# A change to a kernel

A Trainium2 kernel in raw Bass. Each change is traced through the code before it is run; then its result is given, and at the end why.

## The inputs

The reference program's inputs, by name, type and shape:

~~~text
L0_attn_x_bld: float32 [2, 1024, 128]
L0_attn_Wq: float32 [128, 16, 64]
L0_attn_Wkv_down: float32 [128, 32]
L0_attn_Wk_up: float32 [32, 16, 64]
L0_attn_Wv_up: float32 [32, 16, 64]
L0_attn_Wout: float32 [16, 64, 128]
L0_ffn_base_W: float32 [128, 128]
L0_ffn_base_b: float32 [128]
L0_ffn_shared_A: float32 [16, 128]
L0_ffn_shared_B: float32 [128, 16]
L0_ffn_routed_A: float32 [6, 16, 128]
L0_ffn_routed_B: float32 [6, 128, 16]
L0_ffn_router_W: float32 [6, 128]
L0_ffn_router_b: float32 [6]
L0_c: float32 [2, 128]
L0_wmod: float32 [128, 768]
L1_attn_in_proj_w: float32 [384, 128]
L1_attn_in_proj_b: float32 [384]
L1_attn_out_w: float32 [128, 128]
L1_attn_out_b: float32 [128]
L1_ffn_norm_w: float32 [128]
L1_ffn_w_macro: float32 [4, 128]
L1_ffn_w_micro: float32 [4, 2, 128]
L1_ffn_w1: float32 [8, 256, 128]
L1_ffn_w2: float32 [8, 128, 256]
L1_c: float32 [2, 128]
L1_wmod: float32 [128, 768]
~~~

## The kernel

This version passes the check below. Parts that the changes do not touch are left out, as marked.

~~~python
from contextlib import ExitStack
import numpy as np
import concourse.bass as bass
from concourse import mybir
F32 = mybir.dt.float32
F16 = mybir.dt.float16
BF16 = mybir.dt.bfloat16
ALU = mybir.AluOpType
ACT = mybir.ActivationFunctionType
AX = mybir.AxisListType
P = 128
B, L, D = 2, 1024, 128
T = B * L
NT = T // P
CH = 512
NC = T // CH
H0, C0, HD0 = 16, 32, 64
GR = 4
NG = B * H0 // GR
QB = L // P
NH, HD1, WIN, SHIFT = 8, 16, 64, 32
NGR, E1, F1 = 4, 8, 256
UP = 64.0
NEG = -1e30
LN_EPS = 1e-5
TILES = [
    (0, [(0, 0, 0), (1, 128, 512)]),
    (0, [(2, 256, 0), (3, 384, 256)]),
    (1, [(0, 0, 0), (1, 0, 512)]),
    (1, [(2, 0, 0), (3, 0, 512)]),
    (1, [(4, 0, 0), (5, 128, 512)]),
    (1, [(6, 256, 0), (7, 384, 256)]),
]
NTL = len(TILES)
MASKED = {0: 0, 1: 1, 4: 2, 5: 3}
SUB = 2 * NTL
CHUNK_END = {1: 0, 5: 1}
FILLS = [(j, i, h) for j in range(GR) for i in range(QB) for h in range(1 + (i >= 4))]
NF = len(FILLS)
SHARE = [4, 3, 6, 6, 4, 3, 4, 3, 7, 8, 0, 0]
assert sum(SHARE) == NF and len(SHARE) == SUB
TURN = SUB - 2
Q_LOTS = [(0, 1), (1, 2), (2, GR), (GR, NG)]
LATER_Q = [(n // 2, n % 2) for n in range(2, 2 * NG)]
def fills_of(k):
    return list(range(sum(SHARE[:k]), sum(SHARE[:k + 1])))
def later_q_of(k):
    return LATER_Q[2 * k:2 * k + 2]
def program(nc, a, out):
    with ExitStack() as ctx:
        def sb(name, shape, dt=F32):
            return ctx.enter_context(nc.sbuf_tensor(name, shape, dt))
        def sem(name):
            return ctx.enter_context(nc.semaphore(name))
        bank = [ctx.enter_context(nc.psum_tensor(f"bank{i}", [P, CH], F32)) for i in range(2)]
        stT = ctx.enter_context(nc.psum_tensor("stT", [P, 2, 2 * CH], F32))
        bankY = ctx.enter_context(nc.psum_tensor("bankY", [P, CH], F32))
        bankM = ctx.enter_context(nc.psum_tensor("bankM", [P, CH], F32))
        quad = [stT[:, i // 2, (i % 2) * CH:(i % 2 + 1) * CH] for i in range(4)]
        identf = sb("identf", [P, P])
        identb = sb("identb", [P, P], BF16)
        maskb = sb("maskb", [P, P], BF16)
        mean_w = sb("mean_w", [P, P])
        epsc = sb("epsc", [P, 2])
        x_rows = sb("x_rows", [P, NT, P])
        xT = sb("xT", [P, T])
        xc = sb("xc", [P, T])
        sq = sb("sq", [P, T])
        rstd = sb("rstd", [P, T])
        hT = sb("hT", [P, T])
        cT = sb("cT", [P, 2, B])
        csil = sb("csil", [P, 3, 2 * B])
        wmod = sb("wmod", [P, 2, 6 * D])
# ... lines 74 to 76 left out
        NR = R0 * (E0 + 1)
# ... lines 78 to 83 left out
        earlier = sb("earlier", [P, E0, E0])
# ... lines 85 to 88 left out
        head_of = sb("head_of", [P, NH])
        wv_eo = sb("wv_eo", [P, 2, NH // 2, 2 * HD1])
        bq_s = sb("bq_s", [P, 1])
        ga2 = sb("ga2", [P, B])
        nw = sb("nw", [P, 1])
        wrT = sb("wrT", [P, NGR + E1])
        spread = sb("spread", [104, E1, P], F16)
        attn = ExitStack()
        def sa(name, shape, dt=F32):
            return attn.enter_context(nc.sbuf_tensor(name, shape, dt))
        wqT = sa("wqT", [HD0, H0, D])
        wkT = sa("wkT", [HD0, H0, C0])
        wvT = sa("wvT", [HD0, H0, C0])
        wo = sa("wo", [HD0, H0, D])
        wkv = sa("wkv", [P, 3, C0])
        qk = sa("qk", [P, H0 * C0])
        vo = sa("vo", [P, H0 // GR, D])
        vo_now = sa("vo_now", [P, D])
        lat = sa("lat", [97, T], F16)
        latO = sa("latO", [P, NT, 2 * C0])
        q_hi0 = sa("q_hi0", [P, NG // 2, L], F16)
        q_lo0 = sa("q_lo0", [P, NG // 2, L], F16)
        q_hi = [q_hi0[:], xc[:].bitcast(F16).rearrange("p (g t) -> p g t", t=L)]
        q_lo = [q_lo0[:], sq[:].bitcast(F16).rearrange("p (g t) -> p g t", t=L)]
        q_st = sa("q_st", [97, B * H0, L], F16)
        probs = sa("probs", [P, 2, 2, 2 * CH])
        part_max = sa("part_max", [P, 2, GR, QB])
        row_max = sa("row_max", [P, GR * QB])
        neg_max = sa("neg_max", [GR * QB, P], F16)
        y_raw = x_rows[:, 0:NT // 2, :].rearrange("p (c n) d -> p c (n d)", c=2)
        ln_sum = x_rows[:, NT // 2:NT, :].rearrange("p (c n) d -> p c (n d)", c=2)
        inv_sum = sa("inv_sum", [P, 2, CH])
        y_n = sa("y_n", [P, 2, CH])
        attn.close()
        lg = sb("lg", [P, NT, 12])
        pr = sb("pr", [P, NT, 12])
        st = sb("st", [P, 6, NT, 4])
        gt = sb("gt", [P, NT, 36])
        eq = sb("eq", [P, NT, 36])
        rank = sb("rank", [P, NT, 6])
        wts = sb("wts", [P, NT, 8])
        wx = sb("wx", [P, NT, NR])
        wxT = sb("wxT", [NR, T])
        lowr = sb("lowr", [NR, 2, CH])
        ffn = sb("ffn", [P, 2, CH])
        hwin = sb("hwin", [P, 2, P])
        qw = sb("qw", [P, 2, P])
        kw = sb("kw", [P, 2, P])
        kx = sb("kx", [P, 2, 2, NH, WIN])
        vw = sb("vw", [P, 2, 2, P])
        mx = sb("mx", [P, 2, NH])
        sub = sb("sub", [P, 2, NH, WIN])
        pw = sb("pw", [P, 2, NH, WIN])
        sm = sb("sm", [P, 2, NH])
        rs = sb("rs", [P, 2, NH])
        pn = sb("pn", [P, 2, NH * WIN])
        pT = sb("pT", [P, NH // 2 * P])
        w1 = sb("w1", [P, E1 * F1])
        w2 = sb("w2", [P, E1 * F1])
        w1h = sb("w1h", [P, 2, E1 * F1], F16)
        w2h = sb("w2h", [P, 2, E1 * F1], F16)
        xnh = sb("xnh", [P, 2, T], F16)
        cT16 = sb("cT16", [104, T], F16)
        hid = sb("hid", [P, 2, 2 * CH])
        hidh = sb("hidh", [P, 2, 2, 2 * CH], F16)
        cw = sb("cw", [P, 2, CH])
        yw = sb("yw", [P, 2, CH])
        S = {n: sem(n) for n in (
            "c_loaded", "w_attn_loaded", "ident_step", "consts", "csil_step", "silu_ready", "mod_product", "mod_ready",
            "gate_step", "x_turned", "xT_ready", "qk_product", "qk_ready", "vo_product", "vo_ready", "lat_product",
            "lat_hi", "lat_ready", "latO_product", "latO_ready", "q_product", "q_hi_ready", "q_lo_ready",
            "scores_ready", "max_taken", "row_max_ready", "max_turned", "neg_max_ready", "max_placed",
            "st_ready", "exp_done", "masked", "pv_done", "y_done", "ln_done", "y_copied", "inv_ready", "y_n_ready",
            "vo_now_ready", "pool_passed", "proj_done", "x_updated", "out_turned", "out_rows", "stored")}
        x_loaded = [sem(f"x_loaded{c}") for c in range(NC)]
        q_placed = [sem(f"q_placed{i}") for i in range(len(Q_LOTS))]
        N = {n: sem("n_" + n) for n in ("mean", "centred", "squared", "var", "ln", "rstd", "scaled", "h")}
        W = {n: sem("w_" + n) for n in (
            "small_loaded", "w12_loaded", "consts_b", "logits", "logit_ready", "exp_in", "exp_out", "weights_ready",
            "wx_turned", "wxT_ready", "low_product", "low_ready", "ffn_product", "ffn_ready", "x_ffn",
            "prep", "hwin_ready", "q_product", "k_product", "v_product", "q_ready", "k_biased", "k_ready", "v_ready", "s_product", "max_ready",
            "sub_ready", "exp_ready", "sum_ready", "inv_ready", "p_ready", "p_turned", "pT_ready", "o_product",
            "o_ready", "att_product", "att_ready", "x_att",
            "w_hi", "w_lo", "dchain", "pchain")}
        E = {n: sem("e_" + n) for n in (
            "xn_scaled", "xn", "xn_hi", "xn_lo", "logits", "exp_in", "exp_out", "weights_ready", "cw_turned", "c_hi", "c_lo", "pre", "act",
            "hid_hi", "hid_lo", "y", "cb", "cw", "yw", "z")}
        x_final = sem("x_final")
        x_dram = a["x"].rearrange("b (n p) d -> p (b n) d", p=P)
        out_dram = out.rearrange("b (n p) d -> p (b n) d", p=P)
        block = ctx.enter_context(nc.Block())
        def steps(eng, body):
            body(0, 0, None, None)
            body(1, 0, 0, None)
            with eng.Fori(2, 4) as s:
                body(s, 0, 0, 0)
            body(4, 1, 0, 0)
            body(5, 1, 1, 0)
            with eng.Fori(6, 8) as s:
                body(s, 1, 1, 1)
            body(8, None, 1, 1)
            body(9, None, None, 1)
        def norm_count(k, name, v):
            if name in ("squared", "var", "ln", "rstd"):
                return NC * k + v
            return NC * min(k, 3) + (2 if name == "h" and k == 3 else 0) + v
        def loop_count(k, name, v):
            once = ("exp_in", "exp_out", "logits", "weights_ready")
            return k * (1 if name in once else NC if name in per_chunk else NC * E1) + v
        per_chunk = ("xn", "xn_hi", "xn_lo", "cw_turned", "c_hi", "c_lo")
        def need(eng, s, v):
            if not isinstance(v, int) or v > 0:
                eng.wait_ge(s, v)
        def windows(eng, body):
            body(0, True, False, False, 0)
            body(1, True, True, False, 1)
            body(2, True, True, True, 0)
            body(3, True, True, True, 1)
            with eng.Fori(2, NT // 2) as n:
                body(2 * n, True, True, True, 0)
                body(2 * n + 1, True, True, True, 1)
            body(NT, False, True, True, 0)
            body(NT + 1, False, False, True, 1)
        def experts(eng, ahead, unit):
            def chunk(c, last):
                for e in range(E1):
                    if e < E1 - 1:
                        ahead(c, e + 1)
                    elif not last:
                        ahead(c + 1, 0)
                    unit(c, e)
# ... lines 220 to 224 left out
        def shifted_pieces(c):
            b, at = c // 2, (c % 2) * CH
            if at == 0:
                return [((b + 1) * L - SHIFT, b * L, SHIFT), (b * L, b * L + SHIFT, CH - SHIFT)]
            return [(b * L + at - SHIFT, b * L + at, CH)]
        h2_count = sum(len(shifted_pieces(c)) for c in range(NC))
        oT = rstd
        z = hT
        @block.sync
        def _(sp):
# ... lines 235 to 252 left out
            for lot, (g0, g1) in enumerate(Q_LOTS):
                sp.wait_ge(S["q_hi_ready"], 2 * g1)
                sp.wait_ge(S["q_lo_ready"], 2 * g1)
                bq, g2, g3 = g0 // GR, g0 % GR, g0 % GR + g1 - g0
                for row, src in ((0, q_hi), (C0, q_lo), (2 * C0, q_hi)):
                    for j in range(GR):
                        sp.dma_start(q_st[row:row + C0, GR * g0 + j:GR * g1:GR, :],
                                     src[bq][C0 * j:C0 * j + C0, g2:g3, :]).then_inc(q_placed[lot], 16)
            def body(s, bm, be, bp):
                if bm is not None:
                    sp.wait_ge(S["neg_max_ready"], s + 1)
                    sp.dma_start(q_st[96:97, bass.ds(GR * s, GR), :].rearrange("o j (i t) -> o (j i) t", t=P),
                                 neg_max[:, :]).then_inc(S["max_placed"], 16)
# ... lines 266 to 274 left out
        def _(pool):
# ... lines 276 to 289 left out
            pool.wait_ge(S["consts"], 4)
            pool.memset(lat[96:97, :], 1.0).then_inc(S["consts"], 1)
            pool.wait_ge(S["consts"], 5)
            pool.memset(latO[:, :, C0:2 * C0], 1.0).then_inc(S["consts"], 1)
            pool.memset(part_max[:], -3e38).then_inc(S["consts"], 1)
            pool.memset(earlier[:], 1.0).then_inc(W["pchain"], 1)
            pool.memset(head_of[:], 1.0).then_inc(W["pchain"], 1)
            pool.memset(spread[:], 0.0).then_inc(W["pchain"], 1)
            pool.memset(wv_eo[:], 0.0).then_inc(W["pchain"], 1)
            pool.wait_ge(W["pchain"], 4)
            pool.affine_select(out=earlier[:], in_=earlier[:], compare_op=ALU.is_ge, fill=0.0, base=-1,
                               pattern=[[1, E0], [-1, E0]], channel_multiplier=0).then_inc(W["pchain"], 1)
            pool.affine_select(out=head_of[:], in_=head_of[:], compare_op=ALU.is_ge, fill=0.0, base=0,
                               pattern=[[-HD1, NH]], channel_multiplier=1).then_inc(W["pchain"], 1)
            pool.affine_select(out=spread[:], in_=spread[:], compare_op=ALU.not_equal, fill=1.0 / UP, base=0,
                               pattern=[[-1, E1], [0, P]], channel_multiplier=1).then_inc(W["pchain"], 1)
            pool.wait_ge(W["pchain"], 7)
            pool.affine_select(out=head_of[:], in_=head_of[:], compare_op=ALU.is_ge, fill=0.0, base=HD1 - 1,
                               pattern=[[HD1, NH]], channel_multiplier=-1).then_inc(W["pchain"], 1)
            pool.affine_select(out=spread[:], in_=spread[:], compare_op=ALU.not_equal, fill=1.0 / UP, base=-96,
                               pattern=[[-1, E1], [0, P]], channel_multiplier=1).then_inc(W["pchain"], 1)
            pool.wait_ge(W["small_loaded"], 16 * 12)
            wv = wqkv[:, 2 * D:3 * D].rearrange("p (n e k) -> p n e k", e=2, k=HD1)
            for e in range(2):
                pool.tensor_copy(wv_eo[:, e, :, e * HD1:(e + 1) * HD1], wv[:, :, e, :]).then_inc(W["pchain"], 1)
            def body(s, bm, be, bp):
                if bp is not None:
                    pool.tensor_copy(vo_now[:], vo[:, bass.ds(s - 2 - GR * bp, 1), :].rearrange("p o d -> p (o d)"))\
                        .then_inc(S["vo_now_ready"], 1)
                def normalise(c, g):
                    pool.wait_ge(S["inv_ready"], 2 * g + c + 1)
                    pool.wait_ge(S["y_copied"], 8 * g + (6 if c == 0 else 8))
                    if not (isinstance(g, int) and g == 0):
                        pool.wait_ge(S["proj_done"], 2 * (g - 1) + c + 1)
                    pool.tensor_tensor(y_n[:, c, :], y_raw[:, c, :], inv_sum[:, c, :], ALU.mult)\
                        .then_inc(S["y_n_ready"], 1)
                for k in range(SUB):
                    t = k % NTL
                    if be is not None and t in MASKED:
                        n = SUB * (s - 1) + k
                        second = TILES[t][1][1][2]
                        for x in range(2):
                            pool.wait_ge(S["exp_done"], 2 * n + x + 1)
                            pool.sem_inc(S["pool_passed"], 1)
                            tri = probs[:, k % 2, x, 0:2 * second].rearrange("p (u q) -> p u q", u=2)[:, :, 0:P]
                            pool.affine_select(out=tri, in_=tri, compare_op=ALU.is_ge, fill=0.0, base=0,
                                               pattern=[[0, 2], [1, P]], channel_multiplier=-1)\
                                .then_inc(S["masked"], 1)
                    if k == 0 and bp is not None:
                        normalise(1, s - 2)
                    if be is not None and k == NTL + 3:
                        normalise(0, s - 1)
                if bp is not None:
                    pool.wait_ge(S["proj_done"], 2 * (s - 1))
            steps(pool, body)
            pool.wait_ge(S["x_updated"], 2 * NG)
            pool.memset(wx[:, :, 0:R0], 1.0).then_inc(W["consts_b"], 1)
            pool.memset(cT16[0:96, :], 0.0).then_inc(W["consts_b"], 1)
            def window(j, first, second, third, par):
                if first:
                    need(pool, W["v_product"], j - 1)
                    pool.wait_ge(N["h"], norm_count(2, "h", h2_count))
                    pool.tensor_copy(hwin[:, par, :], hT[:, bass.ds(j * P, P)]).then_inc(W["hwin_ready"], 1)
                if second:
                    i, q = j - 1, 1 - par
                    pool.wait_ge(W["inv_ready"], i + 1)
                    need(pool, W["p_turned"], i - 1)
                    pool.tensor_tensor(pn[:, q, :].rearrange("p (h k) -> p h k", h=NH), pw[:, q],
                                       rs[:, q, :].unsqueeze(2).broadcast_to([P, NH, WIN]), ALU.mult)\
                        .then_inc(W["p_ready"], 1)
            windows(pool, window)
            for k in range(2):
                def unit(c, e):
                    u = E1 * c + e
                    pool.wait_ge(E["yw"], loop_count(k, "yw", u + 1))
                    need(pool, E["z"], loop_count(k, "z", u))
                    pool.sem_inc(S["pool_passed"], 1)
                    zc = z[:, bass.ds(c * CH, CH)]
                    pool.tensor_tensor(zc, zc, yw[:, e % 2, :], ALU.add).then_inc(E["z"], 1)
                experts(pool, lambda c, e: None, unit)
        @block.tensor
        def _(pe):
# ... lines 372 to 385 left out
            def norm(k, x_ready, centre):
                def mean(c):
                    x_ready(pe, c)
                    if c >= 2:
                        pe.wait_ge(N["centred"], norm_count(k, "centred", c - 1))
                    mm(quad[c % 2], mean_w[:], xT[:, c * CH:(c + 1) * CH], start=True, stop=True)\
                        .then_inc(N["mean"], 1)
                def var(c):
                    pe.wait_ge(N["squared"], norm_count(k, "squared", c + 1))
                    if c >= 2:
                        pe.wait_ge(N["ln"], norm_count(k, "ln", c - 1))
                    mm(quad[2 + c % 2], mean_w[:], sq[:, c * CH:(c + 1) * CH], start=True, stop=True)\
                        .then_inc(N["var"], 1)
                for i in range(NC + 1):
                    if i < NC and centre:
                        mean(i)
                    if i >= 1:
# ... lines 403 to 405 left out
            for h in range(H0):
                m = mm(bank[0][:, h * C0:(h + 1) * C0], wqT[:, h, :], wkT[:, h, :], start=True, stop=True)
            m.then_inc(S["qk_product"], 1)
            for g in range(H0 // GR):
                for j in range(GR):
                    h = GR * g + j
                    m = mm(bank[1][C0 * j:C0 * j + C0, g * D:(g + 1) * D], wvT[:, h, :], wo[:, h, :],
                           start=True, stop=True)
            m.then_inc(S["vo_product"], 1)
            pe.wait_ge(S["qk_ready"], 1)
            pe.wait_ge(S["vo_ready"], 1)
            def latents(c):
                pe.wait_ge(N["h"], norm_count(0, "h", c + 1))
                if c >= 2:
                    pe.wait_ge(S["lat_ready"], c - 1)
                mm(bank[c % 2][0:96, :], wkv[:].rearrange("p r c -> p (r c)"), hT[:, c * CH:(c + 1) * CH],
                   start=True, stop=True).then_inc(S["lat_product"], 1)
            def queries(g, c):
                n = 2 * g + c
                b = g // GR
                if n >= 4:
                    pe.wait_ge(S["q_lo_ready"], n - 3)
                mm(quad[n % 4], qk[:, (g % GR) * P:(g % GR + 1) * P],
                   hT[:, b * L + c * CH:b * L + (c + 1) * CH], start=True, stop=True).then_inc(S["q_product"], 1)
# ... lines 430 to 436 left out
            for i in range(NT):
                m = mm(bankY[:, i * C0:(i + 1) * C0], hT[:, i * P:(i + 1) * P], wkv[:, 0, :], start=True, stop=True)
            m.then_inc(S["latO_product"], 1)
            def body(s, bm, be, bp):
                first = isinstance(s, int) and s == 0
                def fill(f):
                    j, i, half = FILLS[f]
                    n = NF * s + f
                    if first and f < 2:
                        if f == 0:
                            pe.wait_ge(S["lat_ready"], NC)
                            pe.wait_ge(S["consts"], 7)
                    else:
                        pe.wait_ge(S["max_taken"], n - 1)
                    width = min(CH, (i + 1) * P - half * CH)
# ... lines 452 to 458 left out
                    m.then_inc(S["scores_ready"], 1)
                def turn_max():
                    pe.wait_ge(S["row_max_ready"], s + 1)
                    if bp is not None:
                        pe.wait_ge(S["x_updated"], 2 * (s - 1))
                    pe.transpose(bankM[0:GR * QB, 0:P], row_max[:], identf[:]).then_inc(S["max_turned"], 1)
                def scores_t(k, x):
                    n = SUB * (s - 1) + k
                    c, segs = TILES[k % NTL]
                    if k == 0 and x == 0:
                        pe.wait_ge(S["max_placed"], 16 * s)
                    if True:
                        if not (isinstance(s, int) and s == 1 and k == 0):
                            pe.wait_ge(S["exp_done"], 2 * n - 1 + x)
                        h = GR * (s - 1) + 2 * (k // NTL) + x
                        for kb, q0, at in segs:
                            m = mm(stT[:, x, at:at + CH - q0], lat[0:97, be * L + kb * P:be * L + (kb + 1) * P],
                                   q_st[0:97, bass.ds(h, 1), c * CH + q0:(c + 1) * CH].rearrange("p o t -> p (o t)"),
                                   start=True, stop=True)
                        m.then_inc(S["st_ready"], 1)
                def values(k, g, bg, part):
                    n = SUB * g + k
                    c, segs = TILES[k % NTL]
                    t = k % NTL
                    if part == 0:
                        if t in MASKED:
                            pe.wait_ge(S["masked"], 16 * g + 8 * (k // NTL) + 2 * MASKED[t] + 2)
                        else:
                            pe.wait_ge(S["exp_done"], 2 * n + 2)
                        if segs[0][0] == 0 and not (isinstance(g, int) and g == 0 and k == 0):
                            v = 4 * g + 2 * (k // NTL) + c
                            pe.wait_ge(S["y_copied"], 2 * v)
                            pe.wait_ge(S["ln_done"], 2 * v)
                    kb, q0, at = segs[part]
                    for x in range(2):
                        m = mm(bankY[64 * x:64 * x + 64, q0:CH], latO[:, bg * QB + kb, :],
                               probs[:, k % 2, x, at:at + CH - q0], start=(kb == 0), stop=(kb == 4 * c + 3))
                    if part == 1:
                        m.then_inc(S["pv_done"], 1)
                def project(c):
                    pe.wait_ge(S["y_n_ready"], 2 * (s - 2) + c + 1)
                    if c == 0:
                        pe.wait_ge(S["vo_now_ready"], s - 1)
                        if be is not None:
                            pe.wait_ge(S["neg_max_ready"], s if bm is not None else NG)
                    else:
                        pe.wait_ge(S["x_updated"], 2 * (s - 2) + 1)
                    mm(bankM[:, :], vo_now[:], y_n[:, c, :], start=True, stop=True).then_inc(S["proj_done"], 1)
                if bm is not None:
                    lots = {0: [0], 1: [1], 4: [3]}.get(s, []) if isinstance(s, int) else [2] if bm == 0 else []
                    for i in lots:
                        pe.wait_ge(q_placed[i], 16 * 3 * GR)
                if be is not None and isinstance(s, int) and s == 1:
                    pe.wait_ge(S["q_lo_ready"], 2 * NG)
                    pe.wait_ge(S["latO_ready"], 1)
                for k in range(SUB if bm is not None or be is not None else 5):
                    before = (k - 1, s - 1, be) if k else (SUB - 1, s - 2, bp)
                    if k and be is None:
                        before = None
                    if before and before[2] is None:
                        before = None
                    work = []
                    if be is not None:
                        work += [lambda: scores_t(k, 0), lambda: scores_t(k, 1)]
                    if before:
                        work += [lambda: values(*before, 0), lambda: values(*before, 1)]
                    if first:
                        work += [lambda q=q: queries(*q) for q in later_q_of(k)]
                    fl = fills_of(k) if bm is not None else []
                    done = 0
                    for n, w in enumerate(work):
# ... lines 530 to 534 left out
                    for f in fl[done:]:
                        fill(f)
                    if bp is not None and k in (2, 4):
                        project(k // 2 - 1)
                    if bm is not None and k == TURN:
                        turn_max()
            steps(pe, body)
# ... lines 542 to 548 left out
            m.then_inc(W["logits"], 1)
            lowb, outb = (bank[1], bankY), (bankM, bank[0])
            def low(c):
                if c >= 2:
                    pe.wait_ge(W["low_ready"], c - 1)
                mm(lowb[c % 2][0:NR, :], downT[:], hT[:, c * CH:(c + 1) * CH], start=True, stop=True)\
                    .then_inc(W["low_product"], 1)
# ... lines 556 to 622 left out
            for k in range(2):
# ... lines 624 to 637 left out
                def ahead(c, e):
                    u = E1 * c + e
                    need(pe, E["act"], loop_count(k, "act", u - 1))
                    for f in range(2):
                        at = e * F1 + f * P
                        for t, (wp, xp) in enumerate(((0, 0), (0, 1), (1, 0))):
                            m = mm(stT[:, e % 2, f * CH:(f + 1) * CH], w1h[:, wp, at:at + P],
                                   xnh[:, xp, bass.ds(c * CH, CH)], start=(t == 0), stop=(t == 2))
                    m.then_inc(E["pre"], 1)
                def unit(c, e):
                    u = E1 * c + e
                    need(pe, E["cw"], loop_count(k, "cw", u - 1))
                    mm((bankY, bankM)[e % 2][:], spread[:, e, :], cT16[:, bass.ds(c * CH, CH)],
                       start=True, stop=True).then_inc(E["cb"], 1)
                    pe.wait_ge(E["hid_lo"], loop_count(k, "hid_lo", u + 1))
                    need(pe, E["yw"], loop_count(k, "yw", u - 1))
                    for n, (f, wp, hp) in enumerate([(f, *q) for f in range(2) for q in ((0, 0), (0, 1), (1, 0))]):
                        at = (2 * e + f) * P
                        m = mm(bank[e % 2][:], w2h[:, wp, at:at + P], hidh[:, e % 2, hp, f * CH:(f + 1) * CH],
                               start=(n == 0), stop=(n == 5))
                    m.then_inc(E["y"], 1)
# ... lines 659 to 666 left out
        def _(act):
            A = nc.scalar.activation
# ... lines 669 to 671 left out
            for c in range(NC):
                act.wait_ge(S["x_turned"], c + 1)
                A(xT[:, c * CH:(c + 1) * CH], quad[c], ACT.Copy).then_inc(S["xT_ready"], 1)
            def norm(k, eps, centre):
                src = xc if centre else z
                for i in range(NC + 1):
                    if i < NC:
# ... lines 679 to 681 left out
                        elif k == 4:
                            act.wait_ge(N["h"], norm_count(3, "h", i + 1))
                        else:
                            act.wait_ge(E["z"], loop_count(0, "z", E1 * (i + 1)))
                        A(sq[:, cs], src[:, cs], ACT.Square).then_inc(N["squared"], 1)
                    if i >= 1:
                        cs = slice((i - 1) * CH, i * CH)
                        act.wait_ge(N["var"], norm_count(k, "var", i))
                        A(rstd[:, cs], quad[2 + (i - 1) % 2], ACT.Ln, bias=epsc[:, eps:eps + 1]).then_inc(N["ln"], 1)
                        act.wait_ge(N["ln"], norm_count(k, "ln", i))
                        A(rstd[:, cs], rstd[:, cs], ACT.Exp, scale=-0.5).then_inc(N["rstd"], 1)
            norm(0, 0, True)
            act.wait_ge(S["qk_product"], 1)
            A(qk[:], bank[0][:], ACT.Copy, scale=HD0 ** -0.5).then_inc(S["qk_ready"], 1)
            def latents(c):
                act.wait_ge(S["lat_product"], c + 1)
                A(lat[0:96, c * CH:(c + 1) * CH], bank[c % 2][0:96, :], ACT.Copy).then_inc(S["lat_hi"], 1)
            def queries(g, c):
                n = 2 * g + c
                act.wait_ge(S["q_product"], n + 1)
                A(q_hi[g // GR][:, g % GR, c * CH:(c + 1) * CH], quad[n % 4], ACT.Copy).then_inc(S["q_hi_ready"], 1)
            latents(0)
            latents(1)
            queries(0, 0)
            queries(0, 1)
            latents(2)
            latents(3)
            def body(s, bm, be, bp):
                def exps(k):
                    n = SUB * (s - 1) + k
                    c, segs = TILES[k % NTL]
                    width = segs[1][2] + CH - segs[1][1]
                    for x in range(2):
                        act.wait_ge(S["st_ready"], 2 * n + x + 1)
                        if x == 0 and not (isinstance(s, int) and s == 1 and k < 2):
                            act.wait_ge(S["pv_done"], n - 1)
                        A(probs[:, k % 2, x, 0:width], stT[:, x, 0:width], ACT.Exp).then_inc(S["exp_done"], 1)
                def logs(pair, c, g):
                    act.wait_ge(S["pv_done"], SUB * g + NTL * pair + (2 if c == 0 else NTL))
                    for x in range(2):
                        j = 2 * pair + x
                        A(ln_sum[C0 * j:C0 * j + C0, c, :], bankY[64 * x + C0:64 * x + 2 * C0, :], ACT.Ln)\
                            .then_inc(S["ln_done"], 1)
                    if pair == 1:
                        act.wait_ge(S["ln_done"], 8 * g + (6 if c == 0 else 8))
                        if not (isinstance(g, int) and g == 0):
                            act.wait_ge(S["y_n_ready"], 2 * (g - 1) + c + 1)
                        A(inv_sum[:, c, :], ln_sum[:, c, :], ACT.Exp, scale=-1.0).then_inc(S["inv_ready"], 1)
                for k in range(SUB):
                    if be is not None:
                        exps(k)
                    if k == 0 and bp is not None:
                        logs(1, 1, s - 2)
                    if be is not None:
                        if k == 2:
                            logs(0, 0, s - 1)
                        if k == NTL:
                            logs(0, 1, s - 1)
                        if k == NTL + 2:
                            logs(1, 0, s - 1)
                    if isinstance(s, int) and s == 0:
                        for q in later_q_of(k):
                            queries(*q)
                    if bm is not None and k == TURN:
                        act.wait_ge(S["max_turned"], s + 1)
                        if not (isinstance(s, int) and s == 0):
                            act.wait_ge(S["max_placed"], 16 * s)
                        A(neg_max[:], bankM[0:GR * QB, 0:P], ACT.Copy, scale=-1.0).then_inc(S["neg_max_ready"], 1)
            steps(act, body)
            norm(1, 0, True)
            act.wait_ge(W["exp_in"], 1)
            A(pr[:, :, 0:E0], lg[:, :, 0:E0], ACT.Exp).then_inc(W["exp_out"], 1)
            for c in range(NC):
                act.wait_ge(W["wx_turned"], c + 1)
                A(wxT[:, c * CH:(c + 1) * CH], quad[c][0:NR, :], ACT.Copy).then_inc(W["wxT_ready"], 1)
            outb = (bankM, bank[0])
            for c in range(NC):
# ... lines 759 to 764 left out
            def window(j, first, second, third, par):
# ... lines 766 to 773 left out
                if third:
                    n = j - 2
                    act.wait_ge(W["p_turned"], n + 1)
                    need(act, W["o_product"], n)
                    A(pT[:], quad[2][:], ACT.Copy).then_inc(W["pT_ready"], 1)
                if second:
                    i, q = j - 1, 1 - par
# ... lines 781 to 787 left out
                if first:
                    act.wait_ge(W["v_product"], j + 1)
                    need(act, W["o_product"], j - 1)
                    A(vw[:, par].rearrange("p w c -> p (w c)"), bank[1][:, 0:2 * P], ACT.Copy)\
                        .then_inc(W["v_ready"], 1)
            windows(act, window)
# ... lines 794 to 800 left out
            for dst, src in ((w1h, w1), (w2h, w2)):
                A(dst[:, 0, :], src[:], ACT.Copy, scale=UP).then_inc(W["w_hi"], 1)
            for k in range(2):
                act.preload_act_table_set("natural_log_exp_and_others")
                norm(4 + k, 1, False)
                for c in range(NC):
                    act.wait_ge(E["xn"], loop_count(k, "xn", c + 1))
                    if k:
                        act.wait_ge(E["pre"], loop_count(k - 1, "pre", NC * E1))
                    A(xnh[:, 0, c * CH:(c + 1) * CH], xc[:, c * CH:(c + 1) * CH], ACT.Copy).then_inc(E["xn_hi"], 1)
                act.wait_ge(E["exp_in"], loop_count(k, "exp_in", 1))
                A(pr[:], lg[:], ACT.Exp).then_inc(E["exp_out"], 1)
                act.wait_ge(W["consts_b"], 2)
                for c in range(NC):
                    act.wait_ge(E["cw_turned"], loop_count(k, "cw_turned", c + 1))
                    A(cT16[0:E1, c * CH:(c + 1) * CH], quad[c][0:E1, :], ACT.Copy).then_inc(E["c_hi"], 1)
                def ahead(c, e):
                    u = E1 * c + e
                    act.wait_ge(E["pre"], loop_count(k, "pre", u + 1))
                    need(act, E["hid_lo"], loop_count(k, "hid_lo", u - 1))
                    A(hid[:, e % 2, :], stT[:, e % 2, :], ACT.Silu, scale=1.0 / UP).then_inc(E["act"], 1)
                def unit(c, e):
                    u = E1 * c + e
                    act.wait_ge(E["cb"], loop_count(k, "cb", u + 1))
                    need(act, E["yw"], loop_count(k, "yw", u - 1))
                    A(cw[:, e % 2, :], (bankY, bankM)[e % 2][:], ACT.Copy).then_inc(E["cw"], 1)
                experts(act, ahead, unit)
        def add_ffn(dve, V, c):
            dve.wait_ge(W["ffn_ready"], c + 1)
            cs = slice(c * CH, (c + 1) * CH)
            V.scalar_tensor_tensor(out=xT[:, cs], in0=ffn[:, c % 2, :], scalar=mod[:, 0, 5, c // 2:c // 2 + 1],
                                   in1=xT[:, cs], op0=ALU.mult, op1=ALU.add).then_inc(W["x_ffn"], 1)
        def shifted_pieces_back(c):
            b = c // 2
            if c % 2 == 0:
                return [(b * L + SHIFT, 0, CH)]
            return [(b * L + CH + SHIFT, 0, CH - SHIFT), (b * L, CH - SHIFT, SHIFT)]
        @block.vector
        def _(dve):
            chain = [0]
            dch = S["gate_step"]
            def link(ins):
                chain[0] += 1
                ins.then_inc(dch, 1)
                dve.wait_ge(dch, chain[0])
            V = nc.vector
# ... lines 847 to 851 left out
            def centre(k):
                for c in range(NC):
                    cs = slice(c * CH, (c + 1) * CH)
                    dve.wait_ge(N["mean"], norm_count(k, "mean", c + 1))
                    V.tensor_tensor(xc[:, cs], xT[:, cs], quad[c % 2], ALU.subtract).then_inc(N["centred"], 1)
# ... lines 857 to 868 left out
            def norm(k, l, sh, sc, shifted=False):
                if k:
                    centre(k)
                for c in range(NC):
                    cs = slice(c * CH, (c + 1) * CH)
                    b = c // 2
                    dve.wait_ge(N["rstd"], norm_count(k, "rstd", c + 1))
                    V.scalar_tensor_tensor(out=xc[:, cs], in0=xc[:, cs], scalar=mod[:, l, sc, b:b + 1],
                                           in1=rstd[:, cs], op0=ALU.mult, op1=ALU.mult).then_inc(N["scaled"], 1)
                    dve.wait_ge(N["scaled"], norm_count(k, "scaled", c + 1))
                    for to, at, m in shifted_pieces(c) if shifted else [(c * CH, c * CH, CH)]:
                        V.tensor_scalar(hT[:, to:to + m], xc[:, at:at + m], mod[:, l, sh, b:b + 1], None, ALU.add)\
                            .then_inc(N["h"], 1)
            norm(0, 0, 0, 1)
            dve.wait_ge(S["vo_product"], 1)
            V.tensor_copy(vo[:].rearrange("p g d -> p (g d)"), bank[1][:]).then_inc(S["vo_ready"], 1)
            def latents(c):
                cs = slice(c * CH, (c + 1) * CH)
                dve.wait_ge(S["lat_hi"], c + 1)
                V.tensor_tensor(lat[64:96, cs], bank[c % 2][64:96, :], lat[64:96, cs], ALU.subtract)\
                    .then_inc(S["lat_ready"], 1)
            def queries(g, c):
                n = 2 * g + c
                dve.wait_ge(S["q_hi_ready"], n + 1)
                cs = slice(c * CH, (c + 1) * CH)
                V.tensor_tensor(q_lo[g // GR][:, g % GR, cs], quad[n % 4], q_hi[g // GR][:, g % GR, cs],
                                ALU.subtract).then_inc(S["q_lo_ready"], 1)
            latents(0)
            latents(1)
            queries(0, 0)
            queries(0, 1)
            latents(2)
            latents(3)
            dve.wait_ge(S["latO_product"], 1)
            V.tensor_copy(latO[:, :, 0:C0], bankY[:].rearrange("p (n c) -> p n c", c=C0)).then_inc(S["latO_ready"], 1)
            dve.wait_ge(S["consts"], 7)
            def body(s, bm, be, bp):
                def take(f):
                    j, i, half = FILLS[f]
                    width = min(CH, (i + 1) * P - half * CH)
                    dve.wait_ge(S["scores_ready"], NF * s + f + 1)
                    V.tensor_reduce(part_max[:, half, j, i:i + 1], bank[f % 2][:, 0:width], AX.X, ALU.max)\
                        .then_inc(S["max_taken"], 1)
                def copy_y(pair, c, g):
                    dve.wait_ge(S["pv_done"], SUB * g + NTL * pair + (2 if c == 0 else NTL))
                    if pair == 0 and not (isinstance(g, int) and g == 0):
                        dve.wait_ge(S["y_n_ready"], 2 * (g - 1) + c + 1)
                    for x in range(2):
                        j = 2 * pair + x
                        V.tensor_copy(y_raw[C0 * j:C0 * j + C0, c, :], bankY[64 * x:64 * x + C0, :])\
                            .then_inc(S["y_copied"], 1)
                def update(c):
                    dve.wait_ge(S["proj_done"], 2 * (s - 2) + c + 1)
                    cs = slice(bp * L + c * CH, bp * L + (c + 1) * CH)
                    V.scalar_tensor_tensor(out=xT[:, cs], in0=bankM[:, :], scalar=mod[:, 0, 2, bp:bp + 1],
                                           in1=xT[:, cs], op0=ALU.mult, op1=ALU.add).then_inc(S["x_updated"], 1)
                for k in range(SUB):
                    fl = fills_of(k) if bm is not None else []
                    for f in fl[:-1]:
                        take(f)
                    if k == 0 and bp is not None:
                        copy_y(1, 1, s - 2)
                    if be is not None:
                        if k == 2:
                            copy_y(0, 0, s - 1)
                        if k == NTL:
                            copy_y(0, 1, s - 1)
                        if k == NTL + 2:
                            copy_y(1, 0, s - 1)
                    for f in fl[-1:]:
                        take(f)
                    if isinstance(s, int) and s == 0:
                        for q in later_q_of(k):
                            queries(*q)
                    if bp is not None and k in (2, 4):
                        update(k // 2 - 1)
                    if bm is not None and k == TURN:
                        dve.wait_ge(S["max_taken"], NF * (s + 1))
                        if not (isinstance(s, int) and s == 0):
                            dve.wait_ge(S["max_turned"], s)
                        V.tensor_tensor(row_max[:].rearrange("p (j i) -> p j i", j=GR), part_max[:, 0],
                                        part_max[:, 1], ALU.max).then_inc(S["row_max_ready"], 1)
                if bp is not None:
                    dve.wait_ge(S["x_updated"], 2 * (s - 1))
            steps(dve, body)
            chain2 = [0]
            def then(ins):
                chain2[0] += 1
                ins.then_inc(W["dchain"], 1)
                dve.wait_ge(W["dchain"], chain2[0])
            def softmax_in(x, k):
                g, n = x.shape[2], x.shape[3]
                m = st[:, k, :, 0:g]
                then(V.tensor_reduce(m, x, AX.X, ALU.max))
                then(V.tensor_tensor(x, x, m.unsqueeze(3).broadcast_to([P, NT, g, n]), ALU.subtract))
            def softmax_out(x, k):
                g, n = x.shape[2], x.shape[3]
                m = st[:, k, :, 0:g]
                then(V.tensor_reduce(m, x, AX.X, ALU.add))
                then(V.reciprocal(m, m))
                then(V.tensor_tensor(x, x, m.unsqueeze(3).broadcast_to([P, NT, g, n]), ALU.mult))
# ... lines 970 to 1000 left out
            V.tensor_copy(wx[:, :, R0:NR].rearrange("p t (e r) -> p t e r", r=R0),
                          wts[:, :, 0:E0].unsqueeze(3).broadcast_to([P, NT, E0, R0])).then_inc(W["weights_ready"], 1)
            lowb = (bank[1], bankY)
            for c in range(NC):
                dve.wait_ge(W["low_product"], c + 1)
# ... lines 1006 to 1016 left out
            def window(j, first, second, third, par):
# ... lines 1018 to 1024 left out
                if second:
# ... lines 1026 to 1036 left out
                    need(dve, W["p_ready"], i - 1)
                    V.reciprocal(rs[:, q, :], sm[:, q, :]).then_inc(W["inv_ready"], 1)
            windows(dve, window)
            for c in range(NC):
# ... lines 1041 to 1051 left out
            for k in range(2):
                for c in range(NC):
                    cs = slice(c * CH, (c + 1) * CH)
                    dve.wait_ge(N["rstd"], norm_count(4 + k, "rstd", c + 1))
                    V.scalar_tensor_tensor(out=xc[:, cs], in0=z[:, cs], scalar=nw[:], in1=rstd[:, cs],
                                           op0=ALU.mult, op1=ALU.mult).then_inc(E["xn"], 1)
                for c in range(NC):
# ... lines 1059 to 1090 left out
                def ahead(c, e):
                    u = E1 * c + e
                    dve.wait_ge(E["act"], loop_count(k, "act", u + 1))
                    need(dve, E["y"], loop_count(k, "y", u - 1))
                    V.tensor_copy(hidh[:, e % 2, 0, :], hid[:, e % 2, :]).then_inc(E["hid_hi"], 1)
                    dve.wait_ge(E["hid_hi"], loop_count(k, "hid_hi", u + 1))
                    V.tensor_tensor(hidh[:, e % 2, 1, :], hid[:, e % 2, :], hidh[:, e % 2, 0, :], ALU.subtract)\
                        .then_inc(E["hid_lo"], 1)
                def unit(c, e):
                    u = E1 * c + e
                    dve.wait_ge(E["y"], loop_count(k, "y", u + 1))
                    dve.wait_ge(E["cw"], loop_count(k, "cw", u + 1))
                    need(dve, E["z"], loop_count(k, "z", u - 1))
                    V.tensor_tensor(yw[:, e % 2, :], bank[e % 2][:], cw[:, e % 2, :], ALU.mult).then_inc(E["yw"], 1)
# ... lines 1105 to 1114 left out
def kernel(**inputs):
# ... lines 1116 to 1137 left out
    for name, x in lay.items():
        x = np.ascontiguousarray(x)
        arrays[f"in_{name}"] = x
        args[name] = nc.dram_tensor(f"in_{name}", x.shape, mybir.dt.from_np(x.dtype), kind="ExternalInput").ap()
    out = nc.dram_tensor("out", (B, L, D), F32, kind="ExternalOutput").ap()
# ... lines 1143 to 1146 left out
~~~

## The check

Each version is built for the chip and then run in the instruction-level simulator with its race detector on. The run must end, and the outputs must be finite and agree with the reference within bounds. A version can fail by a data race, a semaphore race, a deadlock, NaN or inf, wrong values, a read of memory that it has not written, or a refusal by the build. The simulator fills memory that was never written with NaN and refuses most reads of bytes that still belong to an earlier tile. The race detector takes semaphore waits and drains, with what follows from them, as order. Queue order serves between TensorE's matmuls and transposes, except in the row-tile case below; on another engine it does not order a compute instruction's write after an earlier compute instruction's read, whatever the distance. It also counts as data races, when nothing orders them, two engines on one PSUM bank and 32-partition quadrant, reads included; two matmuls from different row tiles of one tiling mode into one bank and quadrant; and two Pool instructions in which different Q7 cores both read or both write the same 16 partitions, the cores being counted from each operand's start partition. A wait on an engine's compute instruction covers its earlier compute instructions. Most reads of SBUF or PSUM bytes last written under another tensor's name are refused, padding included.

## Change 1, to the kernel above

~~~diff
--- before.py
+++ after.py
@@ -37,9 +37,9 @@
 CHUNK_END = {1: 0, 5: 1}
 FILLS = [(j, i, h) for j in range(GR) for i in range(QB) for h in range(1 + (i >= 4))]
 NF = len(FILLS)
-SHARE = [4, 3, 6, 6, 4, 3, 4, 3, 7, 8, 0, 0]
+SHARE = [4, 5, 4, 6, 6, 4, 4, 5, 5, 5, 0, 0]
 assert sum(SHARE) == NF and len(SHARE) == SUB
-TURN = SUB - 2
+TURN = SUB - 3
 Q_LOTS = [(0, 1), (1, 2), (2, GR), (GR, NG)]
 LATER_Q = [(n // 2, n % 2) for n in range(2, 2 * NG)]
 def fills_of(k):
@@ -117,6 +117,7 @@
         neg_max = sa("neg_max", [GR * QB, P], F16)
         y_raw = x_rows[:, 0:NT // 2, :].rearrange("p (c n) d -> p c (n d)", c=2)
         ln_sum = x_rows[:, NT // 2:NT, :].rearrange("p (c n) d -> p c (n d)", c=2)
+        y_part = rstd[:, 0:2 * CH].rearrange("p (v t) -> p v t", v=2)
         inv_sum = sa("inv_sum", [P, 2, CH])
         y_n = sa("y_n", [P, 2, CH])
         attn.close()
@@ -158,7 +159,7 @@
             "gate_step", "x_turned", "xT_ready", "qk_product", "qk_ready", "vo_product", "vo_ready", "lat_product",
             "lat_hi", "lat_ready", "latO_product", "latO_ready", "q_product", "q_hi_ready", "q_lo_ready",
             "scores_ready", "max_taken", "row_max_ready", "max_turned", "neg_max_ready", "max_placed",
-            "st_ready", "exp_done", "masked", "pv_done", "y_done", "ln_done", "y_copied", "inv_ready", "y_n_ready",
+            "st_ready", "exp_done", "masked", "pv_done", "y_done", "ln_done", "y_copied", "y_moved", "inv_ready", "y_n_ready",
             "vo_now_ready", "pool_passed", "proj_done", "x_updated", "out_turned", "out_rows", "stored")}
         x_loaded = [sem(f"x_loaded{c}") for c in range(NC)]
         q_placed = [sem(f"q_placed{i}") for i in range(len(Q_LOTS))]
@@ -318,7 +319,7 @@
                         .then_inc(S["vo_now_ready"], 1)
                 def normalise(c, g):
                     pool.wait_ge(S["inv_ready"], 2 * g + c + 1)
-                    pool.wait_ge(S["y_copied"], 8 * g + (6 if c == 0 else 8))
+                    pool.wait_ge(S["y_moved"], 8 * g + (6 if c == 0 else 8))
                     if not (isinstance(g, int) and g == 0):
                         pool.wait_ge(S["proj_done"], 2 * (g - 1) + c + 1)
                     pool.tensor_tensor(y_n[:, c, :], y_raw[:, c, :], inv_sum[:, c, :], ALU.mult)\
@@ -487,8 +488,7 @@
                             pe.wait_ge(S["exp_done"], 2 * n + 2)
                         if segs[0][0] == 0 and not (isinstance(g, int) and g == 0 and k == 0):
                             v = 4 * g + 2 * (k // NTL) + c
-                            pe.wait_ge(S["y_copied"], 2 * v)
-                            pe.wait_ge(S["ln_done"], 2 * v)
+                            pe.wait_ge(S["y_copied"], v)
                     kb, q0, at = segs[part]
                     for x in range(2):
                         m = mm(bankY[64 * x:64 * x + 64, q0:CH], latO[:, bg * QB + kb, :],
@@ -717,10 +717,14 @@
                             act.wait_ge(S["pv_done"], n - 1)
                         A(probs[:, k % 2, x, 0:width], stT[:, x, 0:width], ACT.Exp).then_inc(S["exp_done"], 1)
                 def logs(pair, c, g):
-                    act.wait_ge(S["pv_done"], SUB * g + NTL * pair + (2 if c == 0 else NTL))
+                    act.wait_ge(S["y_copied"], 4 * g + 2 * pair + c + 1)
+                    if pair == 0 and not (isinstance(g, int) and g == 0):
+                        act.wait_ge(S["y_n_ready"], 2 * (g - 1) + c + 1)
                     for x in range(2):
                         j = 2 * pair + x
-                        A(ln_sum[C0 * j:C0 * j + C0, c, :], bankY[64 * x + C0:64 * x + 2 * C0, :], ACT.Ln)\
+                        A(y_raw[C0 * j:C0 * j + C0, c, :], y_part[64 * x:64 * x + C0, c, :], ACT.Copy)\
+                            .then_inc(S["y_moved"], 1)
+                        A(ln_sum[C0 * j:C0 * j + C0, c, :], y_part[64 * x + C0:64 * x + 2 * C0, c, :], ACT.Ln)\
                             .then_inc(S["ln_done"], 1)
                     if pair == 1:
                         act.wait_ge(S["ln_done"], 8 * g + (6 if c == 0 else 8))
@@ -910,13 +914,12 @@
                     V.tensor_reduce(part_max[:, half, j, i:i + 1], bank[f % 2][:, 0:width], AX.X, ALU.max)\
                         .then_inc(S["max_taken"], 1)
                 def copy_y(pair, c, g):
+                    v = 4 * g + 2 * pair + c
                     dve.wait_ge(S["pv_done"], SUB * g + NTL * pair + (2 if c == 0 else NTL))
-                    if pair == 0 and not (isinstance(g, int) and g == 0):
-                        dve.wait_ge(S["y_n_ready"], 2 * (g - 1) + c + 1)
-                    for x in range(2):
-                        j = 2 * pair + x
-                        V.tensor_copy(y_raw[C0 * j:C0 * j + C0, c, :], bankY[64 * x:64 * x + C0, :])\
-                            .then_inc(S["y_copied"], 1)
+                    if not (isinstance(g, int) and v < 2):
+                        dve.wait_ge(S["ln_done"], 2 * (v - 1))
+                        dve.wait_ge(S["y_moved"], 2 * (v - 1))
+                    V.tensor_copy(y_part[:, c, :], bankY[:, :]).then_inc(S["y_copied"], 1)
                 def update(c):
                     dve.wait_ge(S["proj_done"], 2 * (s - 2) + c + 1)
                     cs = slice(bp * L + c * CH, bp * L + (c + 1) * CH)
~~~

### Trace

1. The diff, hunk by hunk.
- `SHARE` is redistributed and `TURN` goes from 10 to 9. This touches `FILLS`, banks 0/1, `part_max`, `row_max`, `bankM`, `neg_max`.
- `y_part` is a new view: `rstd` columns 0..1023 as [128, 2, 512]. It needs no new space.
- One new semaphore, `y_moved`.
- Pool `normalise` waits on `y_moved`, with the old numbers.
- PE `values` waits `y_copied >= v`. Its `ln_done` wait is removed.
- ACT `logs` waits on `y_copied`, plus `y_n_ready` for pair 0. It copies `y_part` to `y_raw` and takes Ln from `y_part` instead of `bankY`.
- DVE `copy_y` makes one whole-bank copy into `y_part[:, c]`. It waits on `ln_done`/`y_moved` and drops its `y_n_ready` wait.

2. `SHARE`: 4+5+4+6+6+4+4+5+5+5 = 48, and NF = 4*(8+4) = 48, with 12 entries, so the assert holds. Fills end at k=9, which is the new TURN. On PE, `turn_max` follows `for f in fl[done:]: fill(f)`. On DVE, the takes of k=9 precede the `max_taken >= 48(s+1)` wait. No fill falls at k=10 or 11. Next step's takes overwrite `part_max` only after `scores_ready` from fills that PE issues behind its `row_max_ready` wait, so the row-max read is ordered before them.

3. Can the new shares deadlock PE against DVE? Fill n waits `max_taken >= n-1`, so the last fill of an iteration with m fills needs only take m-3 of it. DVE places all takes but the last before `copy_y`, so `copy_y` waiting for `pv_done` never starves that iteration's fills, however lines 530-534 (left out) interleave them. In step 0, PE's queries at k need `q_lo_ready` up to n-3 = 2k, which DVE supplies in its iteration k-2. No cycle there.

4. TURN=9 on ACT: it runs `exps(9)`, then waits `max_turned`. PE at k=9 issues `scores_t(9)`, `values(8)`, fills, `turn_max`. DVE before row_max needs `copy_y(1,0)` at k=8, which needs `values(7)`, issued at PE k=8. ACT's `logs(1,0)` at k=8 needs that same copy. None of these depends on ACT's k=9 turn. For `bankM`, `turn_max` waits `x_updated >= 2(s-1)`, met by `update(1)` at k=4. The next `project(0)` waits `neg_max_ready`. This chain closes.

5. First access to `y_part`. `rstd` was written by ACT in `norm(0)` and read by DVE. Queue order would not cover DVE's write after its own earlier read, but each read ends with `dve.wait_ge(N["scaled"], ...)`. ACT's writes are covered by the `N["rstd"]` wait. The bytes keep the name `rstd`, so the renamed view does not offend the tensor-name rule.

6. Counts of `copy_y`, with v = 4g+2*pair+c. For g=0: v=0 and v=1 have fresh slots and no wait; v=2 waits `ln_done`, `y_moved` >= 2; v=3 waits 4. `logs(v-2)` ends at 2(v-2)+2 = 2(v-1), which matches. In the middle, g=3, v=12 waits 22, reached by `logs(10)`. Last, v=31 waits 60, reached by `logs(29)`. With a register g the condition's `isinstance` is false, so the wait is always emitted. The register case g=0 occurs only for `copy_y(1,1,s-2)` at s=2, v=3, wait 4: right.

7. ACT waits `y_copied >= v+1`, one increment per copy: 1 for v=0, 32 for v=31. That orders both reads of `y_part[:, c]` after the whole copy. The copy reads all 128 partitions of `bankY`; are they all written? `values` writes 64 partitions for x=0 and 64 for x=1, and its kb=0 segment has q0=0, so all 512 columns are started. Yes.

8. PE reuse of `bankY`: tile t=0 or t=2 waits `y_copied >= v`, so copies 0..v-1 are finished. For g=0: k=2 waits 1, k=6 waits 2, k=8 waits 3. For g=7, k=0 waits 28. In the attention steps ACT no longer reads `bankY`, so removing the `ln_done` wait uncovers no bank conflict. After attention, PE's `bankY` use follows `project(1)`, whose `y_n_ready` chains through `y_moved` to the last `y_copied`.

9. `y_raw` has changed writer from DVE to ACT. Its memory, `x_rows`, was read by PE's turns, and ACT waited `x_turned` for all four chunks at the start. Pool reads after `y_moved >= 8g+6` or `8g+8`: v=4g+2 ends at 8g+6 and v=4g+3 at 8g+8, exact. ACT overwrites in pair 0 after `y_n_ready >= 2(g-1)+c+1`, which follows Pool's multiply of the same c; pair 1 comes after that wait in ACT's program. The wait also puts the new Ln writes after the earlier `inv_sum` Exp read of `ln_sum`, because Pool had waited `inv_ready`.

10. Does ACT's new `y_n_ready` wait make a cycle? For c=0 at k=2, `normalise(0,g-1)` ran at Pool k=9 of the preceding step. For c=1 at k=6, `normalise(1,s-2)` is at Pool k=0 of the same step. It needs `logs(1,1,s-2)`, at ACT k=0. That needs `copy_y(1,1)` at DVE k=0, then `values(11)` at PE k=0, whose mask belongs to the previous step. The new DVE waits also point back: k=2 to ACT k=8 of the previous step, k=6 to k=0, k=8 to k=2, and next k=0 to k=6. All go backwards.

11. Tail: body(9) runs `values(11)`, `copy_y(1,1,7)` and `logs(1,1,7)`. `norm(1)` on ACT then overwrites `rstd[:, 0:1024]`. ACT's own y_part reads need completion, since ACT's queue does not order that in the detector. `act.wait_ge(S["ln_done"], 8 * g + (6 if c == 0 else 8))` gives 64 at g=7, the last Ln, and covers the earlier Copies. DVE's writes precede through `y_copied` 32.

12. Legality. The DVE copy has one PSUM input and an fp32 SBUF output. ACT reads SBUF at partitions 0/32/64/96 and writes 32 rows at 32j, the quadrant moves that the old Ln and DVE's old copies made from PSUM. The Trainium skill page on ScalarE says copy is filler in every table set, so Copy between Ln and Exp needs no other set. fp32 copies lose nothing. Printed semaphore names come to fewer than the 256 on the core, of which some are reserved, so one more likely fits.

13. Weighing: no fault was followed to a failure. The riskiest new access is `y_part` lying in `rstd`, overwritten by ACT in `norm(1)`; the `ln_done >= 64` wait closes it, and `N["scaled"]` closes its start. Slot reuse closes by the 2(v-1) waits. The hidden fill interleave and partly hidden `norm` leave a small doubt. The forecast is a pass.

Verdict before the run: it passes the check (chance of passing: 90 in 100).

### Result

The version passed the check.

## Why change 1 passed

A near version failed with a data race:

~~~text
RaceCondition: Serialization hazard (Pool instruction with Q7 core 4 reading SBUF partitions 64-79 then Pool instruction with Q7 core 0 reading SBUF partitions 64-79): the earlier instruction is Pool instruction #40 and engine Pool is only synchronized with Pool instructions through #38 when the current instruction issues; two Q7 cores both reading, or both writing, the same 16 SBUF partitions at the same time can corrupt data and hang the Pool engine (seen on trn2 hardware). Make the Pool engine wait for the earlier instruction's completion before it issues the current one.
Earlier instruction:
[cut]
~~~

From that version to this one:

~~~diff
--- before.py
+++ after.py
@@ -325,15 +325,4 @@
                     pool.tensor_tensor(y_n[:, c, :], y_raw[:, c, :], inv_sum[:, c, :], ALU.mult)\
                         .then_inc(S["y_n_ready"], 1)
-                def move_y(pair, c, g):
-                    pool.wait_ge(S["y_copied"], 4 * g + 2 * pair + c + 1)
-                    if pair == 0 and not (isinstance(g, int) and g == 0):
-                        pool.wait_ge(S["y_n_ready"], 2 * (g - 1) + c + 1)
-                    pool.sem_inc(S["pool_passed"], 1)
-                    for x in range(2):
-                        j = 2 * pair + x
-                        pool.tensor_copy(y_raw[C0 * j:C0 * j + C0, c, :], y_part[64 * x:64 * x + C0, c, :])\
-                            .then_inc(S["y_moved"], 1)
-                    pool.wait_ge(S["y_moved"], 8 * g + 4 * pair + 2 * c + 2)
-                    pool.sem_inc(S["pool_passed"], 1)
                 for k in range(SUB):
                     t = k % NTL
@@ -349,13 +338,5 @@
                                 .then_inc(S["masked"], 1)
                     if k == 0 and bp is not None:
-                        move_y(1, 1, s - 2)
                         normalise(1, s - 2)
-                    if be is not None:
-                        if k == 2:
-                            move_y(0, 0, s - 1)
-                        if k == NTL:
-                            move_y(0, 1, s - 1)
-                        if k == NTL + 2:
-                            move_y(1, 0, s - 1)
                     if be is not None and k == NTL + 3:
                         normalise(0, s - 1)
@@ -738,6 +719,10 @@
                 def logs(pair, c, g):
                     act.wait_ge(S["y_copied"], 4 * g + 2 * pair + c + 1)
+                    if pair == 0 and not (isinstance(g, int) and g == 0):
+                        act.wait_ge(S["y_n_ready"], 2 * (g - 1) + c + 1)
                     for x in range(2):
                         j = 2 * pair + x
+                        A(y_raw[C0 * j:C0 * j + C0, c, :], y_part[64 * x:64 * x + C0, c, :], ACT.Copy)\
+                            .then_inc(S["y_moved"], 1)
                         A(ln_sum[C0 * j:C0 * j + C0, c, :], y_part[64 * x + C0:64 * x + 2 * C0, c, :], ACT.Ln)\
                             .then_inc(S["ln_done"], 1)
~~~

The easiest place to break was the move of `y_part` rows 64 to 95 into `y_raw`. Here ACT makes it: `A(y_raw[C0 * j:C0 * j + C0, c, :], y_part[64 * x:64 * x + C0, c, :], ACT.Copy)`, behind the `y_copied` wait and, for pair 0, the `y_n_ready` wait. ACT has no Q7 cores.

The near version made that copy on Pool. The deciding rule, from the check and the message, counts Q7 cores from each operand's start partition. With x=1 the source starts at 64, so core 0 reads partitions 64-79. A Pool instruction over all 128 partitions has core 4 read them. The message names that pair of cores: instruction #40 was not waited for, Pool being synchronized only through #38.

Instruction #40 is likely an `affine_select` mask at k=6, issued just before `move_y(0, 1, s - 1)`. In the first group its wait, `y_copied` 2, follows `pv_done` 6, which rests on `masked` 8; the two masks of k=6 make `masked` 9 and 10. The closing `y_moved` wait comes after the copies.

Pool's remaining instructions in the attention steps, the `vo_now` copy, the masks and `normalise`, use operands starting at partition 0, so each core keeps its own 16 partitions. The hazard is real on trn2; this simulator pass settles nothing about the chip.

The trace in hindsight. Step 9 decided most: ACT now writes `y_raw`, with `y_moved` ending at 8g+6 and 8g+8, and `y_n_ready` guarding reuse. Steps 6, 10 and 11 recount correctly: 2(v-1) gives 22 at v=12 and 60 at v=31, every new wait points back, and `ln_done` 64 precedes `norm(1)`. The trace did not weigh which engine makes the move, the point the near run exposes; this version adds no Pool instruction. Steps 3, 8 and 13 touch left-out lines (the fill interleave, PE's use of `bankY` after attention, part of `norm`); for the simulated run the pass settles those doubts.

To carry over. When a copy that shifts partitions is given to Pool, count the Q7 cores from each operand's start partition, and check that a wait covers every earlier Pool instruction in which another core touches the same 16 partitions in the same direction.
